# A change to a kernel

A Trainium2 kernel in raw Bass. Each change is traced through the code before it is run; then its result is given, and at the end why.

## The inputs

From the reference program:

~~~python
kernel_name = 'mk_early_fusion_d2_tok_img256_r4_4693ea'
~~~

The reference program's inputs, by name, type and shape:

~~~text
x: float32 [32, 64, 64, 3]
txt: float32 [32, 32, 64]
L0_tok_fc0_w: float32 [3, 32]
L0_tok_fc0_b: float32 [32]
L0_tok_sw0: float32 [32, 32, 20, 20]
L0_tok_cw0: float32 [32, 32]
L0_tok_cb0: float32 [32]
L0_tok_sw1: float32 [32, 32, 20, 20]
L0_tok_cw1: float32 [32, 32]
L0_tok_cb1: float32 [32]
L0_tok_sw2: float32 [32, 32, 20, 20]
L0_tok_cw2: float32 [32, 32]
L0_tok_cb2: float32 [32]
L0_tok_sw3: float32 [32, 32, 20, 20]
L0_tok_cw3: float32 [32, 32]
L0_tok_cb3: float32 [32]
L0_tok_fc1_w: float32 [32, 64]
L0_tok_fc1_b: float32 [64]
L0_tok_fc2_w: float32 [64, 1]
L0_tok_fc2_b: float32 [1]
L0_attn_Q: float32 [8, 64, 64]
L0_attn_E: float32 [8, 64, 64]
L0_ffn_router_w1: float32 [64, 32]
L0_ffn_router_b1: float32 [32]
L0_ffn_router_w2: float32 [32, 6]
L0_ffn_router_b2: float32 [6]
L0_ffn_expert_w1: float32 [6, 64, 64]
L0_ffn_expert_b1: float32 [6, 64]
L0_ffn_expert_w2: float32 [6, 64, 64]
L0_ffn_expert_b2: float32 [6, 64]
L0_ffn_expert_w3: float32 [6, 64, 64]
L0_ffn_expert_b3: float32 [6, 64]
L1_attn_W_fused: float32 [195, 64]
L1_attn_W0: float32 [64, 256]
L1_attn_W1: float32 [256, 64]
L1_attn_P0: float32 [64, 256]
L1_attn_P1: float32 [256, 64]
L1_ffn_gate_w: float32 [64, 8]
L1_ffn_gate_b: float32 [8]
L1_ffn_w1: float32 [8, 64, 256]
L1_ffn_b1: float32 [8, 256]
L1_ffn_w2: float32 [8, 256, 64]
L1_ffn_b2: float32 [8, 64]
~~~

## The kernel

This version passes the check below. Parts that the changes do not touch are left out, as marked.

~~~python
from contextlib import ExitStack
import numpy as np
import concourse.bass as bass
from concourse import mybir
F32 = mybir.dt.float32
ALU = mybir.AluOpType
ACT = mybir.ActivationFunctionType
AX = mybir.AxisListType
NB = 32
NT = 96
DM = 64
TOK = NB * NT
EPS = 1e-5
MAX_LR = 0.1
def bc(ap, *shape):
    return ap.broadcast_to(list(shape))
class Steps:
    def __init__(self, eng, sem, base=0):
        self.eng, self.sem, self.base, self.n = eng, sem, base, 0
    def mark(self, ins):
        ins.then_inc(self.sem, 1)
        self.n += 1
        return self.n
    def link(self, ins):
        self.mark(ins)
        self.eng.wait_ge(self.sem, self.base + self.n)
C = 32
S = 64
# ... lines 29 to 54 left out
def image_network(nc, x, h_out, ident, consts, fc0_w, fc0_b, sw, cw, cb, fc1_w, fc1_b, fc2_w, fc2_b):
    RING = 6
    PH = 8
    with ExitStack() as ctx:
        sb = lambda n, sh: ctx.enter_context(nc.sbuf_tensor("im_" + n, sh, F32))
        sem = lambda n: ctx.enter_context(nc.semaphore("im_" + n))
# ... lines 61 to 76 left out
        ring = ctx.enter_context(nc.psum_tensor("im_ring", [128, RING, 512], F32))
        acc = ctx.enter_context(nc.psum_tensor("im_acc", [128, 2, 512], F32))
        zeroed, loaded, cw_in, cw_turned, cw_ready = sem("zeroed"), sem("loaded"), sem("cw_in"), sem("cw_turned"), sem("cw_ready")
# ... lines 80 to 130 left out
        w_in, bias_in, xi_in = sem("w_in"), sem("bias_in"), [sem("xi_in0"), sem("xi_in1")]
        ho_ready, ho_stored = sem("ho_ready"), sem("ho_stored")
        FC0_FILLS, LAYER_FILLS, FC_FILLS = 4 * 9, 4 * 8 + 10 + 4 * 21, 4 * 10
        HALF_FILLS = FC0_FILLS + NL * LAYER_FILLS + FC_FILLS
        LAYER_ACC, HALF_ACC = 4 * PH, NL * 4 * PH + 4 * PH * 2
# ... lines 136 to 146 left out
        with nc.Block() as block:
            @block.sync
            def _(sp):
                for half in range(2):
                    base = half * HALF_FILLS
# ... lines 152 to 192 left out
            def _(pe):
# ... lines 194 to 254 left out
                for half in range(2):
# ... lines 256 to 261 left out
                    with pe.Fori(0, NL) as l:
                        f = Fills(at, l * LAYER_FILLS)
                        first, acc_base = f.n, acc_at + l * LAYER_ACC
# ... lines 265 to 322 left out
            def _(dve):
# ... lines 324 to 328 left out
                for half in range(2):
# ... lines 330 to 336 left out
                    with dve.Fori(0, NL) as l:
# ... lines 338 to 359 left out
                        def turned(g):
# ... lines 361 to 398 left out
def layernorm_transposed(nc, sems, turn, H, XN, sq, XT, ident):
    G = 4
    with ExitStack() as ctx:
        st = ctx.enter_context(nc.sbuf_tensor(f"ln_st{turn}", [NT, 8, NB], F32))
        ps = ctx.enter_context(nc.psum_tensor(f"ln_ps{turn}", [DM, 4, 512], F32))
        step, var_ready, root_ready, normed = sems["step"], sems["var_ready"], sems["root_ready"], sems["normed"]
        turned, copied_a, copied_v = sems["turned"], sems["copied_a"], sems["copied_v"]
# ... lines 406 to 448 left out
def linear_attention(nc, H, XT, ident, rows_in, Q, E):
    NH = 8
    with ExitStack() as ctx:
        sb = lambda n, sh: ctx.enter_context(nc.sbuf_tensor(n, sh, F32))
        pb = lambda n, sh: ctx.enter_context(nc.psum_tensor(n, sh, F32))
        sem = lambda n: ctx.enter_context(nc.semaphore(n))
# ... lines 455 to 467 left out
        HH = NH // 2 * NT
# ... lines 469 to 477 left out
        with nc.Block() as block:
# ... lines 479 to 487 left out
            def _(pool):
                P = nc.gpsimd
# ... lines 490 to 494 left out
                P.affine_select(out=causal[:, :], in_=causal[:, :], compare_op=ALU.is_ge, fill=0.0,
                                base=0, pattern=[[1, NT]], channel_multiplier=-1).then_inc(mask_ready, 1)
# ... lines 497 to 557 left out
            def _(dve):
# ... lines 559 to 567 left out
                def masked(k, n):
                    dve.wait_ge(om_done, n + 1)
                    dve.wait_ge(r_done, n + 1)
                    for h2 in range(2):
                        ins = V.tensor_tensor(om[:, k, 4 * h2:4 * h2 + 4, :], psO[0:NT, k, h2, 0:HH].rearrange("u (h t) -> u h t", h=4),
                                              bc(causal[:, :].unsqueeze(1), NT, 4, NT), ALU.mult)
                    ins.then_inc(om_ready, 1)
                def add(k, n):
# ... lines 576 to 586 left out
def top_two_experts(nc, H, XT, router_w1, router_b1, router_w2, router_b2, w1, b1, w2, b2, w3, b3):
    NE, RH, NP = 6, 32, 3
    G = 4
    N = G * NT
    NG = NB // G
    with ExitStack() as ctx:
        sb = lambda n, sh: ctx.enter_context(nc.sbuf_tensor("ff_" + n, sh, F32))
        pb = lambda n, sh: ctx.enter_context(nc.psum_tensor("ff_" + n, sh, F32))
        sem = lambda n: ctx.enter_context(nc.semaphore("ff_" + n))
# ... lines 596 to 604 left out
        first = sb("first", [NT, NB, NE])
# ... lines 606 to 621 left out
        step = sem("step")
# ... lines 623 to 627 left out
        with nc.Block() as block:
# ... lines 629 to 645 left out
            def _(pool):
                nc.gpsimd.memset(w2s[:, :, :], 0.0).then_inc(blocks_zero, 1)
                nc.gpsimd.memset(w3s[:, :, :], 0.0).then_inc(blocks_zero, 1)
                for e in range(NE):
                    ins = nc.gpsimd.memset(prio[:, e:e + 1], float(NE - e))
# ... lines 651 to 684 left out
            def _(act):
# ... lines 686 to 695 left out
                with act.Fori(0, NG) as g:
# ... lines 697 to 699 left out
                    for p in range(NP):
                        act.wait_ge(h2_done, NP * g + p + 1)
                        ins = nc.scalar.activation(h2[:, 0, p, :], psB[:, p, 0:N], ACT.Relu, bias=b2s[:, p:p + 1])
                        ins.then_inc(h2_ready, 1)
            @block.vector
            def _(dve):
# ... lines 706 to 738 left out
                with dve.Fori(0, NG) as g:
                    t = Steps(dve, vstep, g * (3 * G))
                    for j in range(G):
                        b, k = g * G + j, j % 2
                        dve.wait_ge(eo_done, G * g + j + 1)
                        V.tensor_tensor(eo[:, k, :], psC[:, k, 0:NE * DM], b3s[:, :], ALU.add).then_inc(eo_read, 1)
# ... lines 745 to 749 left out
def best_expert(nc, H, XT, ident, gate_w, gate_b, w1, b1, w2, b2):
# ... lines 751 to 753 left out
    G = 4
    N = G * NT
    NG = NB // G
    with ExitStack() as ctx:
        sb = lambda n, sh: ctx.enter_context(nc.sbuf_tensor("sw_" + n, sh, F32))
        pb = lambda n, sh: ctx.enter_context(nc.psum_tensor("sw_" + n, sh, F32))
        sem = lambda n: ctx.enter_context(nc.semaphore("sw_" + n))
# ... lines 761 to 784 left out
        centred, exp_ready, step = sem("centred"), sem("exp_ready"), sem("step")
        ch_ready, turned, taken, counted, back, gate_ready = sem("ch_ready"), sem("turned"), sem("taken"), sem("counted"), sem("back"), sem("gate_ready")
# ... lines 787 to 790 left out
        with nc.Block() as block:
# ... lines 792 to 803 left out
            def _(pool):
# ... lines 805 to 811 left out
                with pool.Fori(1, NG) as g:
                    pool.wait_ge(hid_done, NE * KT * g)
                    nc.gpsimd.tensor_copy(xs[:, :], XT[:, bass.ds(g * N, N)]).then_inc(staged, 1)
            @block.tensor
            def _(pe):
# ... lines 817 to 821 left out
                for g in range(NG):
# ... lines 823 to 826 left out
                    mm.then_inc(turned, 1)
# ... lines 828 to 863 left out
            def _(dve):
# ... lines 865 to 871 left out
                V.tensor_tensor(pr[:, :, :], lg, across(gb[:, :]), ALU.add).then_inc(lg_ready, 1)
                dve.wait_ge(lg_ready, 1)
                s.link(V.reduce_max(mx[:, 0, :], pr[:, :, :], AX.X))
                V.tensor_tensor(pr[:, :, :], pr[:, :, :], wide(mx[:, 0, :]), ALU.subtract).then_inc(centred, 1)
# ... lines 876 to 884 left out
                for g in range(NG):
                    dve.wait_ge(turned, g + 1)
# ... lines 887 to 895 left out
                with dve.Fori(0, NG) as g:
                    t = Steps(dve, vstep, g * (2 * G))
                    for n in range(1, NE * KT, 2):
# ... lines 899 to 901 left out
                        V.tensor_scalar(hid[:, n // KT, n % KT, :], psA[:, n % 4, 0:N], b1s[:, n // KT, n % KT:n % KT + 1], 0.0, ALU.add, ALU.max).then_inc(hid_v, 1)
                    for j in range(G):
                        b, k = g * G + j, j % 2
                        dve.wait_ge(eo_done, G * g + j + 2)
                        V.tensor_tensor(eo[:, k, :], psC[:, k, :], b2s[:, :], ALU.add).then_inc(eo_read, 1)
# ... lines 907 to 919 left out
FH = 256
NC = 16
NCH = NT // NC
QB = 8
HB = NB // 2
def memory_tensors(nc, ctx):
    sb = lambda n, sh: ctx.enter_context(nc.sbuf_tensor("mem_" + n, sh, F32))
    dr = lambda n, sh: nc.dram_tensor("mem_" + n + "_dram", sh, F32).ap()
    return dict(
# ... lines 929 to 931 left out
        z_base=sb("z_base", [128, 2, NB, NT]),
        w_bs=sb("w_bs", [128, NCH - 1, 4, NT]), g_bs=sb("g_bs", [128, NCH - 1, 4, NT]),
# ... lines 934 to 939 left out
        hist_h=dr("hist_h", [128, 2, NCH, NB, NC]), hist_dz=dr("hist_dz", [128, 2, NCH, NB, NC]),
# ... lines 941 to 943 left out
def memory_setup(nc, M, H, XT, ident, inject, W_fused, W0, W1, P0, P1):
    NQ = 3 * DM
    G = 4
    N = G * NT
    NG = NB // G
    with ExitStack() as ctx:
        sb = lambda n, sh: ctx.enter_context(nc.sbuf_tensor("ms_" + n, sh, F32))
        pb = lambda n, sh: ctx.enter_context(nc.psum_tensor("ms_" + n, sh, F32))
        sem = lambda n: ctx.enter_context(nc.semaphore("ms_" + n))
# ... lines 953 to 957 left out
        sg = sb("sg", [NT, 2, 2, NQ])
# ... lines 959 to 965 left out
        loaded, turned, taken = sem("loaded"), sem("turned"), sem("taken")
        k_stored = sem("k_stored")
        step, zeroed = sem("step"), sem("zeroed")
# ... lines 969 to 977 left out
        with nc.Block() as block:
# ... lines 979 to 1004 left out
            def _(pool):
                nc.gpsimd.memset(M["b0"][:, :, :, :], 0.0).then_inc(zeroed, 1)
            @block.tensor
            def _(pe):
# ... lines 1009 to 1011 left out
                T(psT[0:DM, 0, 128:128 + NQ + 3 - 128], wf[0:NQ + 3 - 128, 1, :], ident[0:NQ + 3 - 128, 0:NQ + 3 - 128]).then_inc(turned, 1)
# ... lines 1013 to 1016 left out
                mm.then_inc(turned, 1)
# ... lines 1018 to 1031 left out
                for what in range(4):
                    if what == 3:
                        pe.wait_ge(made, MADE["w"])
                    for g in range(NG if what != 2 else NG // 2):
# ... lines 1036 to 1044 left out
                        mm.then_inc(turned, 1)
# ... lines 1046 to 1062 left out
                pe.wait_ge(made, MADE["base"])
# ... lines 1064 to 1068 left out
            def _(act):
# ... lines 1070 to 1074 left out
                for j in range(NB // 2):
# ... lines 1076 to 1078 left out
                    A(sg[:, j % 2, :, :].rearrange("t a c -> t (a c)"), psF[:, j % 2, 0:2 * NQ], ACT.Sigmoid).then_inc(act_done, 1)
                act.wait_ge(made, MADE["sq"])
                A(nrm[:, 1, :], nrm[:, 0, :], ACT.Sqrt).then_inc(act_done, 1)
                for j in range(12):
                    act.wait_ge(pe_done, GATES + NB // 2 + NG + j + 1)
                    A(M["z_base"][:, j // 6, :, :].rearrange("p b t -> p (b t)")[:, j % 6 * 512:(j % 6 + 1) * 512], psG[:, j % 2, :], ACT.Copy).then_inc(act_done, 1)
                act.wait_ge(act_done, ROOT + 12)
            @block.vector
            def _(dve):
# ... lines 1088 to 1091 left out
                dve.wait_ge(zeroed, 1)
                for b2 in range(2):
                    ins = V.tensor_tensor(M["b0"][:, :, b2, b2 * DM:(b2 + 1) * DM], w1[:, :, :], p1[:, :, :], ALU.add)
                ins.then_inc(made, 1)
                dve.wait_ge(turned, 1)
                s.link(V.tensor_copy(wft[:, :, :].rearrange("d a c -> d (a c)")[:, 0:NQ + 3], psT[0:DM, 0, 0:NQ + 3]))
                V.tensor_copy(gcol[:, :, :], bc(wft[:, 1, NQ - 128:NQ - 128 + 3].unsqueeze(2), DM, 3, 128)).then_inc(made, 1)
                dve.wait_ge(turned, 2)
                for b2 in range(2):
                    h = slice(b2 * DM, (b2 + 1) * DM)
                    ins = V.tensor_copy(M["b0t"][h, :], psT[h, 1, b2 * FH:(b2 + 1) * FH])
                s.link(ins)
                for j in range(NB // 2):
                    dve.wait_ge(act_done, GATES + j + 1)
                    V.tensor_tensor(fp[:, 2 * j:2 * j + 2, :], psF[:, j % 2, 0:2 * NQ].rearrange("t (a c) -> t a c", a=2), sg[:, j % 2, :, :], ALU.mult).then_inc(fp_ready, 1)
# ... lines 1107 to 1109 left out
                for a in range(2):
                    sq = work[0:NT, :, 0:DM]
                    s.link(V.tensor_tensor(sq, qk[:, :, a, :], qk[:, :, a, :], ALU.mult))
                    ins = V.reduce_sum(nrm[:, 0, a * NB:(a + 1) * NB], sq, AX.X)
                    if a == 0:
                        s.link(ins)
                ins.then_inc(made, 1)
# ... lines 1117 to 1125 left out
                for a in range(2):
                    ins = V.tensor_tensor(qk[:, :, a, :], qk[:, :, a, :], bc(nrm[:, 1, a * NB:(a + 1) * NB].unsqueeze(2), NT, NB, DM), ALU.mult)
                ins.then_inc(made, 1)
# ... lines 1129 to 1145 left out
                for what in range(4):
                    for g in range(NG if what != 2 else NG // 2):
                        dve.wait_ge(turned, n + 1)
                        src = psT[:, n % 4, 0:N]
                        if what < 2:
                            ins = V.tensor_copy((kT, qT)[what][:, g * N:(g + 1) * N], src[0:DM])
                        elif what == 2:
                            ins = V.tensor_copy(M["v_y"][:, g * G:(g + 1) * G, :].rearrange("p b t -> p (b t)"), src)
                        else:
                            ins = V.tensor_copy(by_chunk(eta)[:, g * G:(g + 1) * G], src[0:NT].rearrange("t (b c s) -> t b c s", b=G, s=NC))
                        ins.then_inc(taken, 1)
# ... lines 1157 to 1172 left out
                for m in range(2 * (NCH - 1)):
                    dve.wait_ge(bs_turned, m + 1)
                    V.tensor_copy((M["w_bs"], M["g_bs"])[m % 2][:, m // 2, :, :].rearrange("p q t -> p (q t)"), psT[:, m % 4, 0:4 * NT]).then_inc(bs_ready, 1)
                dve.wait_ge(bs_ready, 2 * (NCH - 1))
BF16 = mybir.dt.bfloat16
PAIRS = ((0, 0), (0, 1), (1, 0), (1, 1), (0, 2), (2, 0))
def memory_scan(nc, M, H_room, hist_y, ident, cols_in, rows_in, own_in):
    GW = QB * NC
    with ExitStack() as ctx:
        sb = lambda n, sh: ctx.enter_context(nc.sbuf_tensor("sc_" + n, sh, F32))
        sem = lambda n: ctx.enter_context(nc.semaphore("sc_" + n))
        bf = lambda n, sh: ctx.enter_context(nc.sbuf_tensor("sc_" + n, sh, BF16))
        h_t, dy_t = bf("h_t", [128, NCH - 1, 3, 4, FH]), bf("dy_t", [128, NCH - 1, 3, 2, 128])
        h_f, dy_f = bf("h_f", [128, NCH - 1, 3, 2, NB * NC]), bf("dy_f", [128, NCH - 1, 3, HB * NC])
        b0_f, b0_t = bf("b0_f", [128, 3, 2, 2, 128]), bf("b0_t", [128, 3, FH])
        h_now, dy_now = bf("h_now", [128, 2, 3, 4 * QB]), bf("dy_now", [128, 2, 3, 2 * QB])
        dz_t = sb("dz_t", [128, 4, FH])
        hist_h, hist_dz = sb("hist_h", [128, 2, 2, NB, NC]), sb("hist_dz", [128, 2, 2, NB, NC])
        g_mask = sb("g_mask", [128, NCH - 1, 4, QB, NC])
        wm = sb("wm", [128, 2, 2, NCH - 1, 2 * QB])
        own = sb("own", [128, QB])
        coef, coef_rest = sb("coef", [128, 2, NCH - 1, 2 * QB]), sb("coef_rest", [128, 2, NCH - 1, 2 * QB])
        coef_y, coef_h = bf("coef_y", [128, 2, 3, NCH - 1, 2 * QB]), bf("coef_h", [128, 2, 3, NCH - 1, 2 * QB])
        room = H_room[:, :, :].rearrange("p b d -> p (b d)")
        prod, z_prod = (room[:, n * 1024:(n + 1) * 1024].rearrange("p (g a x) -> p g a x", g=2, a=2) for n in range(2))
        dy_rest = sb("dy_rest", [128, 2 * GW])
        now_rest = sb("now_rest", [128, 2, 4 * QB])
        y_prod = sb("y_prod", [128, 2, GW])
# ... lines 1201 to 1207 stand in the diff
        ps = ctx.enter_context(nc.psum_tensor("sc_ps", [128, 8, 512], F32))
        score_h = lambda g: ps[:, g, 0:(NCH - 1) * 2 * QB].rearrange("p (c j) -> p c j", c=NCH - 1)
        score_y = lambda g: ps[:, g, 128:128 + (NCH - 1) * 2 * QB].rearrange("p (c j) -> p c j", c=NCH - 1)
        first_y = lambda g: ps[:, g, 256:256 + QB]
        first_h = lambda g: ps[:, g, 320:320 + 4 * QB]
        hh = lambda g: ps[:, 2 + g, 0:GW]
        yy = lambda g: ps[:, 2 + g, GW:3 * GW]
        past_y = lambda g: ps[:, 4 + g, 0:2 * QB]
        past_h = lambda g: ps[:, 4 + g, 64:64 + 4 * QB]
        quads = lambda x: x.rearrange("p (a c b) -> p a c b", a=2, c=2)
        h_at = lambda x, g, c, i: x[:, :, c % 2, :, bass.ds(i, 1)].rearrange("p a (c b) s -> p a c (b s)", c=2)[:, :, :, QB * g:QB * (g + 1)]
        y_at = lambda g, c, i: hist_y[:, c, QB * g:QB * (g + 1), bass.ds(i, 1)].rearrange("p b s -> p (b s)")
        cols_at = lambda x, g, t: x[:, QB * g:QB * (g + 1), bass.ds(t, 1)].rearrange("p b s -> p (b s)")
        chunk = lambda x, a, g, c: x[:, a, c % 2, :, :].rearrange("p (c b) s -> p c b s", c=2)[:, :, QB * g:QB * (g + 1), :]
        both = lambda x, g, c: x[:, :, c % 2, :, :].rearrange("p a (c b) s -> p a c (b s)", c=2)[:, :, :, GW * g:GW * (g + 1)]
        w_in, g_rows_in = [sem("w_in0"), sem("w_in1")], [sem("g_in0"), sem("g_in1")]
        parts_ready, split_ready, hi_ready, rest_ready, mid_ready, dumped = sem("parts_ready"), sem("split_ready"), sem("hi_ready"), sem("rest_ready"), sem("mid_ready"), [sem("dumped0"), sem("dumped1")]
        ones_in, zeroed, step = sem("ones_in"), sem("zeroed"), sem("step")
# ... lines 1226 to 1232 stand in the diff
            slot = hist_h[:, :, s, :, :].rearrange("p a b s -> p a (b s)")
            yield slot, lambda w: h_f[:, c - 1, w, :, :], room[:, 0:1024].rearrange("p (a x) -> p a x", a=2)
            yield (ps[:, 0:2, :].rearrange(flat), lambda w: h_t[:, c - 1, w, :, :].rearrange(flat), room[:, 1024:2048])
            yield (hist_y[:, c - 1, :, :].rearrange(flat), lambda w: dy_f[:, c - 1, w, :], y_prod[:, :, :].rearrange(flat))
            yield ps[:, 4, 0:2 * GW], lambda w: dy_t[:, c - 1, w, :, :].rearrange(flat), dy_rest[:, :]
        with nc.Block() as block:
            @block.sync
            def _(sp):
                sp.dma_start(cols[:, :, :], cols_in).then_inc(ones_in, 16)
                sp.dma_start(rows_[:, :, :], rows_in).then_inc(ones_in, 16)
                sp.dma_start(own[:, :], own_in).then_inc(ones_in, 16)
                for c in range(NCH):
                    def rows(k, t, turn):
                        if turn is not None:
                            sp.wait_ge(yw_ready, 2 * turn)
                            sp.wait_ge(z_ready, 2 * turn)
                        for b2 in range(2):
                            sp.dma_start(w_row[b2 * DM:(b2 + 1) * DM, k, :],
                                         M["w_rows"][bass.ds(t, 1), c, b2 * HB:(b2 + 1) * HB, :].rearrange("t b s -> t (b s)").broadcast_to([DM, HB * NC])).then_inc(w_in[k], 16)
                        sp.dma_start(g_row[:, k, :], M["g_rows"][bass.ds(t, 1), c, :, :].rearrange("t b s -> t (b s)").broadcast_to([128, NB * NC])).then_inc(g_rows_in[k], 16)
                    if c == 0:
                        for k in range(2):
                            rows(k, k, None)
                        with sp.Fori(1, NC // 2) as i:
                            for k in range(2):
                                rows(k, 2 * i + k, 2 * i + k - 1)
                    else:
                        with sp.Fori(0, NC // 2) as i:
                            for k in range(2):
                                rows(k, c * NC + 2 * i + k, c * NC + 2 * i + k - 1)
                for n in range(2):
                    sp.wait_ge(dumped[n], 16 * NCH)
            @block.gpsimd
            def _(pool):
                P = nc.gpsimd
                for t in (hist_h, hist_dz):
                    P.memset(t[:, :, :, :, :], 0.0).then_inc(zeroed, 1)
                P.memset(hist_y[:, :, :, :], 0.0).then_inc(zeroed, 1)
                P.memset(dy_pad[:, :, :, :], 0.0).then_inc(zeroed, 1)
                P.memset(dy_now[:, :, :, :], 0.0).then_inc(zeroed, 1)
# ... lines 1273 to 1304 stand in the diff
                def dump(c):
                    for n, x in (("h", hist_h), ("dz", hist_dz)):
                        nc.scalar.dma_start(M["hist_" + n][:, :, c, :, :], x[:, :, c % 2, :, :]).then_inc(dumped[c % 2], 16)
                act.wait_ge(ones_in, 48)
                for c in range(NCH):
                    if c >= 1:
                        n = 4 * (c - 1)
                        act.wait_ge(dz_ready, 2 * c * NC)
                        dump(c - 1)
                        for j, (src, parts, rest) in enumerate(split_work(c)):
                            if j in (1, 3):
                                act.wait_ge(turned, 5 * (c - 1) + (2 if j == 1 else 5))
                            A(parts(0), src, ACT.Copy).then_inc(hi_ready, 1)
                        for j, (src, parts, rest) in enumerate(split_work(c)):
                            act.wait_ge(rest_ready, n + j + 1)
                            A(parts(1), rest, ACT.Copy).then_inc(mid_ready, 1)
                        act.wait_ge(base_done, c * (2 * NCH - 1 - c) // 2)
                    with act.Fori(0, NC // 2) as i:
                        for k in range(2):
                            for g in range(2):
                                act.wait_ge(z_ready, 2 * (c * NC + 2 * i + k) + g + 1)
                                A(sg[:, g, :], z[:, g, :], ACT.Sigmoid).then_inc(sg_ready, 1)
                        if c < NCH - 1:
                            A(g_mask[:, c:NCH - 1, :, bass.ds(i, 1), :].rearrange("p c q b t -> p c q (b t)"),
                              M["g_bs"][:, c, :, (c + 1) * NC:NT].rearrange("p q (c t) -> p c q t", t=NC), ACT.Copy,
                              scale=own[:, bass.ds(i, 1)]).then_inc(g_masked, 1)
                act.wait_ge(dz_ready, 2 * NT)
                dump(NCH - 1)
            @block.tensor
            def _(pe):
# ... lines 1335 to 1337 left out
                for c in range(NCH):
                    if c >= 1:
                        pe.wait_ge(dz_ready, 2 * c * NC)
                        for n, x in ((0, hist_h), (2, hist_dz)):
                            for q in range(4):
# ... lines 1343 to 1345 left out
                                if q % 2 == 1:
                                    mm.then_inc(turned, 1)
                        for g in range(2):
                            mm = T(ps[:, 4, g * 128:(g + 1) * 128], hist_y[:, c - 1, g * QB:(g + 1) * QB, :].rearrange("p b s -> p (b s)"), ident[:, :])
                        mm.then_inc(turned, 1)
# ... lines 1351 to 1362 left out
                    with pe.Fori(0, NC) as i:
                        t = c * NC + i
                        def forward_scores(g):
# ... lines 1366 to 1375 left out
                            pe.wait_ge(prod_ready, 2 * t + g + 1)
# ... lines 1377 to 1386 left out
                        def backward_scores(g):
# ... lines 1388 to 1395 left out
                            pe.wait_ge(yprod_ready, 2 * t + g + 3)
                            for b2 in range(2):
                                mm = MM(yy(g)[:, b2 * GW:(b2 + 1) * GW], rows_[:, b2, :], y_prod[:, g, :], start=True, stop=True)
                            mm.then_inc(yy_done, 1)
                        def backward_past(g):
                            if c >= 1:
                                pe.wait_ge(coef_ready, 4 * (t - NC) + 2 + g + 1)
                                for a in range(2):
                                    for b2 in range(2):
                                        o = (2 * a + b2) * QB
                                        for n, (cc, (w, m)) in enumerate((cc, p) for cc in range(c) for p in PAIRS):
                                            mm = MM(past_h(g)[:, o:o + QB], h_t[:, cc, w, 2 * b2 + g, a * 128:(a + 1) * 128], coef_h[:, g, m, cc, b2 * QB:(b2 + 1) * QB],
# ... lines 1408 to 1413 left out
                        forward_past(1)
                        backward_past(0)
                        backward_scores(1)
                        backward_past(1)
            @block.vector
            def _(dve):
                V = nc.vector
                V.sem_inc(yprod_ready, 2)
                s = Steps(dve, step)
                for parts, x, left in ((lambda w: b0_f[:, w, :, :, :].rearrange("p a c m -> p (a c m)"), M["b0"][:, :, :, :].rearrange("p a c m -> p (a c m)"), room[:, 0:512]),
                                       (lambda w: b0_t[:, w, :], M["b0t"][:, :], room[:, 1024:1024 + FH])):
                    s.link(V.tensor_copy(parts(0), x))
                    V.tensor_tensor(parts(1), x, parts(0), ALU.subtract)
                    s.link(V.tensor_tensor(left, x, parts(0), ALU.subtract))
                    s.link(V.tensor_tensor(parts(2), left, parts(1), ALU.subtract))
# ... lines 1429 to 1445 stand in the diff
                        full, rest = coef[:, g, 0:c, :], coef_rest[:, g, 0:c, :]
                        V.tensor_tensor(hi, score(g)[:, 0:c, :], wm[:, k, g, 0:c, :], ALU.mult)
                        s.mark(V.tensor_tensor(full, score(g)[:, 0:c, :], wm[:, k, g, 0:c, :], ALU.mult))
                        beside[0]()
                        dve.wait_ge(step, s.base + s.n)
                        V.tensor_tensor(mid, full, hi, ALU.subtract)
                        s.mark(V.tensor_tensor(rest, full, hi, ALU.subtract))
                        beside[1]()
                        dve.wait_ge(step, s.base + s.n)
                        V.tensor_tensor(lo, rest, mid, ALU.subtract).then_inc(coef_ready, 1)
                        beside[2]()
                    def silu(s, g, t, i):
                        dve.wait_ge(sg_ready, 2 * t + g + 1)
                        V.tensor_tensor(h_at(hist_h, g, c, i), quads(z[:, g, :]), quads(sg[:, g, :]), ALU.mult).then_inc(h_ready, 1)
                        hi, mid, lo = (h_now[:, g, w, :] for w in range(3))
                        V.tensor_tensor(hi, z[:, g, :], sg[:, g, :], ALU.mult).then_inc(step, 1)
                        s.n += 1
                        dve.wait_ge(step, s.base + s.n)
                        dve.wait_ge(h_ready, 2 * t + g + 1)
                        V.tensor_tensor(quads(mid), h_at(hist_h, g, c, i), quads(hi), ALU.subtract)
                        s.link(V.tensor_tensor(quads(now_rest[:, g, :]), h_at(hist_h, g, c, i), quads(hi), ALU.subtract))
                        V.tensor_tensor(lo, now_rest[:, g, :], mid, ALU.subtract).then_inc(parts_ready, 1)
                    def output(s, g, t, k):
                        dve.wait_ge(scores_done, 4 * t + g + 1)
                        def scaled():
                            for b2 in range(2):
                                h, o = slice(b2 * DM, (b2 + 1) * DM), b2 * HB + g * QB
                                ins = V.scalar_tensor_tensor(pred[h, g, :], first_y(g)[h], 2.0 / DM, M["c_f"][h, o:o + QB, bass.ds(t, 1)].rearrange("p b s -> p (b s)"), ALU.mult, ALU.mult)
                            s.mark(ins)
                        def minus_v():
                            s.mark(V.scalar_tensor_tensor(off[:, g, :], cols_at(M["v_y"], g, t), -2.0 / DM, pred[:, g, :], ALU.mult, ALU.add))
                        def this_chunk():
                            dve.wait_ge(hh_done, 2 * t + g + 1)
                            dve.wait_ge(yw_ready, 2 * t + g + 1)
                            s.mark(V.tensor_tensor(y_prod[:, g, :], hh(g), y_w[:, g, :], ALU.mult))
                        if c >= 1:
                            dve.wait_ge(wm_ready, 2 * (t - NC) + g + 1)
                            weigh(s, coef_y, score_h, g, k, (scaled, minus_v, this_chunk))
                        else:
                            scaled()
                            dve.wait_ge(step, s.base + s.n)
                            minus_v()
                            this_chunk()
                        dve.wait_ge(step, s.base + s.n)
                        s.link(V.reduce_sum(ysum[:, g, :], y_prod[:, g, :].rearrange("p (b s) -> p b s", s=NC), AX.X))
                    def output_end(s, g, t, i):
                        if c >= 1:
                            dve.wait_ge(past_y_done, 2 * (t - NC) + g + 1)
                            for b2 in range(2):
                                h = slice(b2 * DM, (b2 + 1) * DM)
                                ins = V.scalar_tensor_tensor(rest[h, g, :], past_y(g)[h, b2 * QB:(b2 + 1) * QB], 2.0 / DM, off[h, g, :], ALU.mult, ALU.add)
                        else:
                            ins = V.tensor_copy(rest[:, g, :], off[:, g, :])
                        s.link(ins)
                        for b2 in range(2):
                            h = slice(b2 * DM, (b2 + 1) * DM)
                            V.scalar_tensor_tensor(dy_pad[h, g, b2, :], ysum[h, g, :], 2.0 / DM, rest[h, g, :], ALU.mult, ALU.add)
                            V.scalar_tensor_tensor(dy_now[h, g, 0, b2 * QB:(b2 + 1) * QB], ysum[h, g, :], 2.0 / DM, rest[h, g, :], ALU.mult, ALU.add)
                        V.scalar_tensor_tensor(y_at(g, c, i), ysum[:, g, :], 2.0 / DM, rest[:, g, :], ALU.mult, ALU.add).then_inc(dy_ready, 1)
                        dve.wait_ge(dy_ready, 2 * t + g + 1)
                        full = dy_pad[:, g, :, :].rearrange("p c b -> p (c b)")
                        V.tensor_tensor(dy_now[:, g, 1, :], full, dy_now[:, g, 0, :], ALU.subtract)
                        s.mark(V.tensor_tensor(now_rest[:, g, 0:2 * QB], full, dy_now[:, g, 0, :], ALU.subtract))
                        V.tensor_tensor(y_prod[:, g, :].rearrange("p (b s) -> p b s", s=NC), y_w[:, g, :].rearrange("p (b s) -> p b s", s=NC),
# ... lines 1510 to 1536 stand in the diff
                            dve.wait_ge(turned, 5 * (c - 1) + 3 + n)
                            V.tensor_copy(dz_t[:, 2 * n:2 * n + 2, :].rearrange("p g f -> p (g f)"), ps[:, 2 + n, :]).then_inc(dz_kept, 1)
                        n = 4 * (c - 1)
                        for j, (src, parts, left) in enumerate(split_work(c)):
                            dve.wait_ge(hi_ready, n + j + 1)
                            V.tensor_tensor(left, src, parts(0), ALU.subtract).then_inc(rest_ready, 1)
                        for j, (src, parts, left) in enumerate(split_work(c)):
                            dve.wait_ge(mid_ready, n + j + 1)
                            dve.wait_ge(rest_ready, n + j + 1)
                            ins = V.tensor_tensor(parts(2), left, parts(1), ALU.subtract)
                        ins.then_inc(split_ready, 1)
                        dve.wait_ge(split_ready, c + 1)
                        for cc in range(c, NCH):
                            n = (c - 1) * (2 * NCH - c) // 2 + cc - c
                            dve.wait_ge(base_done, n + 1)
                            for a in range(2):
                                part = M["z_base"][:, a, :, cc * NC:(cc + 1) * NC]
                                V.tensor_tensor(part, part, ps[:, 6 + a, :].rearrange("p (b s) -> p b s", s=NC), ALU.add).then_inc(base_added, 1)
# ... lines 1555 to 1565 stand in the diff
                        t = c * NC + i
                        s = Steps(dve, step, start + KP + i * ks)
# ... lines 1568 to 1588 stand in the diff
                    for k in range(2):
                        one_step(c * NC // 2 + NC // 2 - 1, k, NC - 2 + k, k == 1)
                    dve.wait_ge(dz_ready, 2 * (c + 1) * NC)
def memory_outputs(nc, M, H, hist_y, ident):
    NS = 4
    NR = HB // 2
    with ExitStack() as ctx:
        sb = lambda n, sh: ctx.enter_context(nc.sbuf_tensor("mo_" + n, sh, F32))
        sem = lambda n: ctx.enter_context(nc.semaphore("mo_" + n))
        hist_h, hist_dz = sb("hist_h", [128, 2, NCH, NB, NC]), sb("hist_dz", [128, 2, NCH, NB, NC])
        hist_in = sem("hist_in")
        kq = sb("kq", [DM, NS, 3, NT])
        w = sb("w", [NT, NS, NT])
        cn = sb("cn", [128, NS, NT])
        dz, hs = sb("dz", [128, NS, 2, NT]), sb("hs", [128, NS, 2, NT])
# ... lines 1604 to 1607 left out
        sg, hq, hqc = (sb(n, [128, NS, 2, NT]) for n in ("sg", "hq", "hqc"))
        psA = ctx.enter_context(nc.psum_tensor("mo_psA", [128, NS, 512], F32))
        psB = ctx.enter_context(nc.psum_tensor("mo_psB", [128, NS, 512], F32))
# ... lines 1611 to 1617 left out
        with nc.Block() as block:
            @block.sync
            def _(sp):
                sp.dma_start(hist_dz[:, :, :, :, :], M["hist_dz"]).then_inc(hist_in, 16)
                sp.dma_start(hist_h[:, :, :, :, :], M["hist_h"]).then_inc(hist_in, 16)
# ... lines 1623 to 1636 left out
            def _(pool):
                P = nc.gpsimd
                P.tensor_copy(dy[:, :, :].rearrange("p b (c s) -> p c b s", s=NC), hist_y[:, :, :, :]).then_inc(dy_rowed, 1)
                def stage(i, k):
                    b = batch(i, k)
                    P.tensor_copy(dz[:, k, :, :].rearrange("p a (c s) -> p a c s", s=NC), hist_dz[:, :, :, bass.ds(b, 1), :].rearrange("p a c b s -> p a c (b s)"))
                    P.tensor_copy(hs[:, k, :, :].rearrange("p a (c s) -> p a c s", s=NC), hist_h[:, :, :, bass.ds(b, 1), :].rearrange("p a c b s -> p a c (b s)")).then_inc(staged, 1)
                def scale(i, k):
                    pool.wait_ge(hq_ready, NS * i + k + 1)
                    P.tensor_tensor(hqc[:, k, :, :], hq[:, k, :, :], bc(cn[:, k:k + 1, :], 128, 2, NT), ALU.mult).then_inc(hqc_ready, 1)
# ... lines 1647 to 1696 left out
            def _(act):
                with act.Fori(0, NR) as i:
# ... lines 1699 to 1701 left out
                    for k in range(NS):
                        act.wait_ge(z_done, NS * i + k + 1)
                        nc.scalar.activation(sg[:, k, :, :], zq(k), ACT.Sigmoid).then_inc(sg_ready, 1)
            @block.vector
            def _(dve):
# ... lines 1707 to 1712 left out
                with dve.Fori(0, NR) as i:
# ... lines 1714 to 1716 left out
                    for k in range(NS):
                        dve.wait_ge(sg_ready, NS * i + k + 1)
                        V.tensor_tensor(hq[:, k, :, :], zq(k), sg[:, k, :, :], ALU.mult).then_inc(hq_ready, 1)
# ... lines 1720 to 1722 left out
                    for k in range(NS):
                        dve.wait_ge(out_done, NS * i + k + 1)
                        row = H[:, bass.ds(batch(i, k), 1), :].rearrange("t b d -> t (b d)")
                        V.tensor_tensor(row, row, psB[0:NT, k, 256:256 + DM], ALU.add).then_inc(added, 1)
                dve.wait_ge(added, NB + NS)
def early_fusion(nc, out, A):
    with ExitStack() as ctx:
        sb = lambda n, sh: ctx.enter_context(nc.sbuf_tensor(n, sh, F32))
# ... lines 1731 to 1765 left out
        with ExitStack() as mem:
            M = memory_tensors(nc, mem)
# ... lines 1768 to 1771 left out
            msb = lambda n, sh: mem.enter_context(nc.sbuf_tensor(n, sh, F32))
            hist_y = msb("hist_y", [128, NCH, HB, NC])
# ... lines 1774 to 1809 left out
~~~

## The check

Each version is built for the chip and then run in the instruction-level simulator with its race detector on. The run must end, and the outputs must be finite and agree with the reference within bounds. A version can fail by a data race, a semaphore race, a deadlock, NaN or inf, wrong values, a read of memory that it has not written, or a refusal by the build. The simulator fills memory that was never written with NaN and refuses most reads of bytes that still belong to an earlier tile. The race detector takes semaphore waits and drains, with what follows from them, as order. Queue order serves between TensorE's matmuls and transposes, except in the row-tile case below; on another engine it does not order a compute instruction's write after an earlier compute instruction's read, whatever the distance. It also counts as data races, when nothing orders them, two engines on one PSUM bank and 32-partition quadrant, reads included; two matmuls from different row tiles of one tiling mode into one bank and quadrant; and two Pool instructions in which different Q7 cores both read or both write the same 16 partitions, the cores being counted from each operand's start partition. A wait on an engine's compute instruction covers its earlier compute instructions. Most reads of SBUF or PSUM bytes last written under another tensor's name are refused, padding included.

## Change 1, to the kernel above

~~~diff
--- before.py
+++ after.py
@@ -1201,7 +1201,7 @@
         y_w = sb("y_w", [128, 2, GW])
         w_row = sb("w_row", [128, 2, HB * NC])
         g_row = sb("g_row", [128, 2, NB * NC])
-        zsum, z, sg, slope, hs, hg, first_part, dh, dh2 = (sb(n, [128, 2, 4 * QB]) for n in ("zsum", "z", "sg", "slope", "hs", "hg", "first_part", "dh", "dh2"))
+        zsum, z_before, z, sg, slope, hs, hg, first_part, dh, dh2 = (sb(n, [128, 2, 4 * QB]) for n in ("zsum", "z_before", "z", "sg", "slope", "hs", "hg", "first_part", "dh", "dh2"))
         pred, off, ysum, rest = (sb(n, [128, 2, QB]) for n in ("pred", "off", "ysum", "rest"))
         dy_pad = sb("dy_pad", [128, 2, 2, QB])
         cols, rows_ = sb("cols", [128, 2, 128]), sb("rows", [128, 2, 128])
@@ -1226,7 +1226,7 @@
         z_ready, sg_ready, h_ready, slope_ready = sem("z_ready"), sem("sg_ready"), sem("h_ready"), sem("slope_ready")
         scores_done, coef_ready, prod_ready, hh_done, past_y_done = (sem(n) for n in ("scores_done", "coef_ready", "prod_ready", "hh_done", "past_y_done"))
         yw_ready, dy_ready, yprod_ready, yy_done, past_h_done = (sem(n) for n in ("yw_ready", "dy_ready", "yprod_ready", "yy_done", "past_h_done"))
-        dz_ready, pool_step, wm_ready = sem("dz_ready"), sem("pool_step"), sem("wm_ready")
+        zprod_ready, dz_ready, pool_step, wm_ready = sem("zprod_ready"), sem("dz_ready"), sem("pool_step"), sem("wm_ready")
         turned, h_kept, dz_kept, base_done, base_added, g_masked = (sem(n) for n in ("turned", "h_kept", "dz_kept", "base_done", "base_added", "g_masked"))
         def split_work(c):
             s, flat = (c - 1) % 2, "p a x -> p (a x)"
@@ -1273,32 +1273,48 @@
                 pool.wait_ge(zeroed, 5)
                 pool.wait_ge(ones_in, 48)
                 for c in range(NCH):
-                    with pool.Fori(0, NC // 2) as i:
+                    pool.wait_ge(g_rows_in[0], (c * NC // 2) * 16 + 16)
+                    if c >= 2:
+                        pool.wait_ge(zeroed, 5 + c - 1)
+                    def one_step(i, k, last):
+                        t = c * NC + 2 * i + k
+                        if c >= 1:
+                            pool.wait_ge(dz_ready, 2 * t - 2)
+                            for g in range(2):
+                                ins = P.tensor_tensor(wm[:, k, g, 0:c, :].rearrange("p c (q b) -> p c q b", q=2),
+                                                      bc(M["w_bs"][:, 0:c, :, bass.ds(t, 1)].rearrange("p c (q h) t -> p c q (h t)", q=2)[:, :, :, g:g + 1], 128, c, 2, QB),
+                                                      bc(own[:, :].unsqueeze(1).unsqueeze(1), 128, c, 2, QB), ALU.mult)
+                                ins.then_inc(wm_ready, 1)
+                        pool.wait_ge(w_in[k], (c * NC + 2 * i) * 16 + 32)
+                        for g in range(2):
+                            pool.wait_ge(yprod_ready, 2 * t + g + 1)
+                            P.tensor_tensor(y_w[:, g, :], w_row[:, k, g * GW:(g + 1) * GW],
+                                            hist_y[:, c, g * QB:(g + 1) * QB, :].rearrange("p b s -> p (b s)"), ALU.mult).then_inc(yw_ready, 1)
+                        for g in range(2):
+                            pool.wait_ge(h_ready, 2 * t + g + 1)
+                            for a in range(2):
+                                ins = P.tensor_tensor(prod[:, g, a, :].rearrange("p (c b s) -> p c b s", c=2, s=NC), chunk(hist_h, a, g, c),
+                                                      bc(hist_h[:, a, c % 2, :, bass.ds(2 * i + k, 1)].rearrange("p (c b) s -> p c b s", c=2)[:, :, QB * g:QB * (g + 1), :], 128, 2, QB, NC), ALU.mult)
+                            ins.then_inc(prod_ready, 1)
+                            h = h_at(hist_h, g, c, 2 * i + k)
+                            P.tensor_tensor(quads(hg[:, g, :]), h, quads(sg[:, g, :]), ALU.mult)
+                            P.tensor_tensor(quads(hs[:, g, :]), h, quads(sg[:, g, :]), ALU.add).then_inc(pool_step, 1)
+                            pool.wait_ge(pool_step, 2 * t + g + 1)
+                            P.tensor_tensor(slope[:, g, :], hs[:, g, :], hg[:, g, :], ALU.subtract).then_inc(slope_ready, 1)
+                        if not last:
+                            pool.wait_ge(g_rows_in[1 - k], (c * NC // 2 + i + k) * 16 + 16)
+                            for g in range(2):
+                                P.tensor_tensor(z_prod[:, g, :, :].rearrange("p a (c x) -> p a c x", c=2), both(hist_dz, g, c),
+                                                bc(g_row[:, 1 - k, :].rearrange("p (c x) -> p c x", c=2)[:, :, GW * g:GW * (g + 1)].unsqueeze(1), 128, 2, 2, GW), ALU.mult).then_inc(zprod_ready, 1)
+                    with pool.Fori(0, NC // 2 - 1) as i:
                         for k in range(2):
-                            t = c * NC + 2 * i + k
-                            if c >= 1:
-                                pool.wait_ge(dz_ready, 2 * t - 2)
-                                for g in range(2):
-                                    ins = P.tensor_tensor(wm[:, k, g, 0:c, :].rearrange("p c (q b) -> p c q b", q=2),
-                                                          bc(M["w_bs"][:, 0:c, :, bass.ds(t, 1)].rearrange("p c (q h) t -> p c q (h t)", q=2)[:, :, :, g:g + 1], 128, c, 2, QB),
-                                                          bc(own[:, :].unsqueeze(1).unsqueeze(1), 128, c, 2, QB), ALU.mult)
-                                    ins.then_inc(wm_ready, 1)
-                            pool.wait_ge(w_in[k], (c * NC + 2 * i) * 16 + 32)
-                            for g in range(2):
-                                pool.wait_ge(yprod_ready, 2 * t + g + 1)
-                                P.tensor_tensor(y_w[:, g, :], w_row[:, k, g * GW:(g + 1) * GW],
-                                                hist_y[:, c, g * QB:(g + 1) * QB, :].rearrange("p b s -> p (b s)"), ALU.mult).then_inc(yw_ready, 1)
-                            for g in range(2):
-                                pool.wait_ge(h_ready, 2 * t + g + 1)
-                                for a in range(2):
-                                    ins = P.tensor_tensor(prod[:, g, a, :].rearrange("p (c b s) -> p c b s", c=2, s=NC), chunk(hist_h, a, g, c),
-                                                          bc(hist_h[:, a, c % 2, :, bass.ds(2 * i + k, 1)].rearrange("p (c b) s -> p c b s", c=2)[:, :, QB * g:QB * (g + 1), :], 128, 2, QB, NC), ALU.mult)
-                                ins.then_inc(prod_ready, 1)
-                                h = h_at(hist_h, g, c, 2 * i + k)
-                                P.tensor_tensor(quads(hg[:, g, :]), h, quads(sg[:, g, :]), ALU.mult)
-                                P.tensor_tensor(quads(hs[:, g, :]), h, quads(sg[:, g, :]), ALU.add).then_inc(pool_step, 1)
-                                pool.wait_ge(pool_step, 2 * t + g + 1)
-                                P.tensor_tensor(slope[:, g, :], hs[:, g, :], hg[:, g, :], ALU.subtract).then_inc(slope_ready, 1)
+                            one_step(i, k, False)
+                    for k in range(2):
+                        one_step(NC // 2 - 1, k, k == 1)
+                    if 1 <= c < NCH - 1:
+                        pool.wait_ge(dumped[(c - 1) % 2], 32 * ((c - 1) // 2 + 1))
+                        pool.wait_ge(turned, 5 * c)
+                        P.memset(hist_dz[:, :, (c + 1) % 2, :, :], 0.0).then_inc(zeroed, 1)
             @block.scalar
             def _(act):
                 A = nc.scalar.activation
@@ -1429,17 +1445,18 @@
                 V.sem_inc(split_ready, 1)
                 K0 = s.n
                 dve.wait_ge(zeroed, 5)
-                KS, KP, K1 = 36, 6, 10
+                KS, KP, K1, KL = 38, 2, 10, 8
                 for c in range(NCH):
-                    def hidden(s, g, t, k, turn):
+                    base_at = lambda g, t: M["z_base"][:, :, :, bass.ds(t, 1)].rearrange("p a (c b) s -> p a c (b s)", c=2)[:, :, :, QB * g:QB * (g + 1)]
+                    def hidden_before(s, g, t):
+                        dve.wait_ge(zprod_ready, 2 * (t - c - 1) + g + 1)
+                        s.link(V.reduce_sum(zsum[:, g, :], z_prod[:, g, :, :].rearrange("p a (b s) -> p (a b) s", s=NC), AX.X))
+                        s.mark(V.tensor_tensor(quads(z_before[:, g, :]), quads(zsum[:, g, :]), base_at(g, t), ALU.add))
+                    def hidden(s, g, t, i, k, turn):
                         dve.wait_ge(g_rows_in[k], turn * 16 + 16)
-                        V.tensor_tensor(z_prod[:, g, :, :].rearrange("p a (c x) -> p a c x", c=2), both(hist_dz, g, c),
-                                        bc(g_row[:, k, :].rearrange("p (c x) -> p c x", c=2)[:, :, GW * g:GW * (g + 1)].unsqueeze(1), 128, 2, 2, GW), ALU.mult).then_inc(step, 1)
-                        s.n += 1
-                        dve.wait_ge(step, s.base + s.n)
-                        s.link(V.reduce_sum(zsum[:, g, :], z_prod[:, g, :, :].rearrange("p a (b s) -> p (a b) s", s=NC), AX.X))
-                        zb = M["z_base"][:, :, :, bass.ds(t, 1)].rearrange("p a (c b) s -> p a c (b s)", c=2)[:, :, :, QB * g:QB * (g + 1)]
-                        V.tensor_tensor(quads(z[:, g, :]), quads(zsum[:, g, :]), zb, ALU.add).then_inc(z_ready, 1)
+                        weight = g_row[:, k, :].rearrange("p (b s) -> p b s", s=NC)[:, :, bass.ds(i, 1)].rearrange("p (c b) s -> p c (b s)", c=2)[:, :, QB * g:QB * (g + 1)]
+                        s.link(V.tensor_tensor(quads(zsum[:, g, :]), h_at(hist_dz, g, c, i), bc(weight.unsqueeze(1), 128, 2, 2, QB), ALU.mult))
+                        V.tensor_tensor(z[:, g, :], z_before[:, g, :], zsum[:, g, :], ALU.add).then_inc(z_ready, 1)
                     def weigh(s, parts, score, g, k, beside=()):
                         beside = [*beside, *[lambda: None] * 3]
                         hi, mid, lo = (parts[:, g, w, 0:c, :] for w in range(3))
@@ -1510,27 +1527,33 @@
                                         bc(hist_y[:, c, QB * g:QB * (g + 1), bass.ds(i, 1)], 128, QB, NC), ALU.mult).then_inc(yprod_ready, 1)
                         dve.wait_ge(step, s.base + s.n)
                         V.tensor_tensor(dy_now[:, g, 2, :], now_rest[:, g, 0:2 * QB], dy_now[:, g, 1, :], ALU.subtract).then_inc(parts_ready, 1)
-                    def gradient_scores(s, g, t, k):
+                    def gradient_scores(s, g, t, k, beside=()):
                         dve.wait_ge(scores_done, 4 * t + 2 + g + 1)
+                        beside = [*beside, *[lambda: None] * 2]
                         def first():
                             cf = M["c_f"][:, :, bass.ds(t, 1)].rearrange("p (c b) s -> p c (b s)", c=2)[:, :, QB * g:QB * (g + 1)]
                             V.tensor_tensor(quads(first_part[:, g, :]), quads(first_h(g)), bc(cf.unsqueeze(1), 128, 2, 2, QB), ALU.mult)
+                            beside[0]()
                         if c >= 1:
-                            weigh(s, coef_h, score_y, g, k, (first,))
+                            weigh(s, coef_h, score_y, g, k, (first, beside[1]))
                         else:
                             first()
-                    def gradient(s, g, t, i):
+                            beside[1]()
+                    def gradient_chunk(s, g, t):
                         dve.wait_ge(yy_done, 2 * t + g + 1)
                         s.link(V.tensor_tensor(prod[:, g, :, :].rearrange("p a (c x) -> p a c x", c=2), both(hist_h, g, c),
                                                bc(yy(g).rearrange("p (c x) -> p c x", c=2).unsqueeze(1), 128, 2, 2, GW), ALU.mult))
                         s.link(V.reduce_sum(dh[:, g, :], prod[:, g, :, :].rearrange("p a (b s) -> p (a b) s", s=NC), AX.X))
-                        s.link(V.tensor_tensor(dh2[:, g, :], dh[:, g, :], first_part[:, g, :], ALU.add))
-                        d = dh2
+                    def add_first(s, g, t):
+                        s.mark(V.tensor_tensor(dh2[:, g, :], dh[:, g, :], first_part[:, g, :], ALU.add))
+                    def add_past(s, g, t):
                         if c >= 1:
                             dve.wait_ge(past_h_done, 2 * (t - NC) + g + 1)
-                            s.link(V.tensor_tensor(dh[:, g, :], dh2[:, g, :], past_h(g), ALU.add))
-                            d = dh
+                            s.mark(V.tensor_tensor(dh[:, g, :], dh2[:, g, :], past_h(g), ALU.add))
+                    def gradient_end(s, g, t, i):
                         dve.wait_ge(slope_ready, 2 * t + g + 1)
+                        dve.wait_ge(step, s.base + s.n)
+                        d = dh if c >= 1 else dh2
                         V.tensor_tensor(h_at(hist_dz, g, c, i), quads(d[:, g, :]), quads(slope[:, g, :]), ALU.mult).then_inc(dz_ready, 1)
                     if c >= 1:
                         for n in range(2):
@@ -1555,11 +1578,12 @@
                         dve.wait_ge(base_added, 2 * n + 2)
                     if c >= 2:
                         dve.wait_ge(dumped[c % 2], 32 * (c // 2))
+                        dve.wait_ge(zeroed, 5 + c - 1)
                     ks = KS if c >= 1 else KS - K1
-                    start = K0 + (0 if c == 0 else NC * (KS - K1) + (c - 1) * NC * KS)
+                    start = K0 + (0 if c == 0 else NC * (KS - K1) - KL + KP + (c - 1) * (NC * KS - KL + KP))
                     s = Steps(dve, step, start)
                     for g in range(2):
-                        hidden(s, g, c * NC, 0, c * NC // 2)
+                        V.tensor_copy(quads(z[:, g, :]), base_at(g, c * NC)).then_inc(z_ready, 1)
                     silu(s, 0, c * NC, 0)
                     assert s.n == KP, s.n
                     def one_step(turn, k, i, last):
@@ -1568,21 +1592,29 @@
                         silu(s, 1, t, i)
                         output(s, 0, t, k)
                         output_end(s, 0, t, i)
+                        if not last:
+                            hidden_before(s, 0, t + 1)
                         output(s, 1, t, k)
                         gradient_scores(s, 0, t, k)
+                        if not last:
+                            hidden_before(s, 1, t + 1)
                         output_end(s, 1, t, i)
-                        gradient(s, 0, t, i)
+                        gradient_chunk(s, 0, t)
+                        gradient_scores(s, 1, t, k, (lambda: add_first(s, 0, t), lambda: add_past(s, 0, t)))
+                        gradient_end(s, 0, t, i)
                         if not last:
                             dve.wait_ge(dz_ready, 2 * t + 1)
-                            hidden(s, 0, t + 1, 1 - k, turn + k)
-                        gradient_scores(s, 1, t, k)
-                        if not last:
+                            hidden(s, 0, t + 1, i, 1 - k, turn + k)
                             silu(s, 0, t + 1, i + 1)
-                        gradient(s, 1, t, i)
+                        gradient_chunk(s, 1, t)
+                        add_first(s, 1, t)
+                        dve.wait_ge(step, s.base + s.n)
+                        add_past(s, 1, t)
+                        gradient_end(s, 1, t, i)
                         if not last:
                             dve.wait_ge(dz_ready, 2 * t + 2)
-                            hidden(s, 1, t + 1, 1 - k, turn + k)
-                        assert s.n == ks - (KP if last else 0), s.n
+                            hidden(s, 1, t + 1, i, 1 - k, turn + k)
+                        assert s.n == ks - (KL if last else 0), s.n
                     with dve.Fori(0, NC // 2 - 1) as j:
                         for k in range(2):
                             one_step(c * NC // 2 + j, k, 2 * j + k, False)
~~~

### Trace

1. The diff, hunk by hunk.
- Tensors: adds SBUF `z_before` [128,2,32] fp32, 256 bytes per partition.
- Semaphores: adds `zprod_ready`.
- Pool: the body becomes `one_step`, with a loop of 7 trips plus a tail. New waits on `g_rows_in`, the `z_prod` products moved here, and a memset of one `hist_dz` slot.
- DVE: constants `KS, KP, K1, KL = 38, 2, 10, 8`. `hidden` is split into `hidden_before` and `hidden`.
- DVE: `gradient_scores` takes `beside`. `gradient` is split into `gradient_chunk`, `add_first`, `add_past`, `gradient_end`.
- DVE: new `zeroed` wait, new `start`, and `z` at a chunk start is a copy of `z_base`.
- DVE: the order inside `one_step` changes.

2. Do the step counts agree?
- A step with c>=1, in order: silu(1) 2, output(0) 6, output_end(0) 2, hidden_before(0) 2, output(1) 6, gradient_scores(0) 2, hidden_before(1) 2, output_end(1) 2.
- Then gradient_chunk(0) 2, gradient_scores(1) 2+1+1, hidden(0) 1, silu(0) 2, gradient_chunk(1) 2, add_first and add_past 2, hidden(1) 1.
- The sum is 38, which is `KS`.
- At c=0 four `weigh` calls (8) and two add_past (2) drop out, giving 28, so `K1`=10 holds.
- The last step omits 4+2+2=8=`KL`. The prefix is one silu, 2=`KP`.
- A chunk totals KP+16*ks-KL, which is what `start` adds. Both asserts hold.

3. `zprod_ready`. Pool makes 15 pairs per chunk. Before step t=16c+i there are 2(15c+i)=2(t-c). DVE calls `hidden_before(s, g, t + 1)`, waiting for 2(t-c)+g+1. At t=0 that is 1 and 2. At t=14 it is 29 and 30. At t=16, c=1, it is 31 and 32. All exact.

4. `g_rows_in` counts. Row t+1 sits in slot 1-k.
- At k=0 it is entry 8c+i of slot 1. At k=1 it is entry 8c+i+1 of slot 0. The Pool wait `(c * NC // 2 + i + k) * 16 + 16` fits both.
- SP sends row t+1 after `yw_ready` and `z_ready` reach 2t, both met before Pool's products of step t. No cycle here.
- Row 16c is no longer read. Is its DMA still ordered before row 16c+2 overwrites the slot? Pool waits `(c * NC // 2) * 16 + 16` at the chunk head, then its y_w increments bring `yw_ready` to 2(16c+1), which SP awaits. Ordered. Two row DMAs of one slot are also never in flight together, so full counts mean landed data.

5. Can a row DMA overwrite `g_row` while Pool reads it? Row t' waits `z_ready` 2(t'-1), so z(t'-2) is done. That z follows `hidden_before`, which waited for the Pool products using row t'-2. DVE's own read of `weight` is linked before z. Covered.

6. Pool reads all of `both(hist_dz, g, c)` at step t. Is dz(t-1) visible? Both `h_ready` waits of step t come first. silu(1,t) follows `dve.wait_ge(dz_ready, 2 * t + 2)` of the previous step, so yes. Does DVE's write of slot i at step t race the read? `gradient_end(g)` comes after `hidden_before(g)`, which waited for `zprod_ready`. The last step of a chunk has no product. No race.

7. `z_prod` reuse. Pool's write at step t+1 follows `h_ready` 2(t+1)+2, while the reduce of step t was linked by DVE earlier. At a chunk change `split_work` puts remainders into `room[:, 1024:2048]`. ACT's read is awaited through `mid_ready` and DVE's through `split_ready`, both before the new h. The opening use for `b0_t` is linked. The bytes keep one tensor name.

8. Values. z(t+1) was the sum over the chunk. Now Pool's products are taken while slot i is supposed to be zero, and `hidden` adds weight(i)*dz(t). A stale slot i would add a wrong term, so is it zero?
- Chunks 0 and 1 use the initial memset.
- For chunk 2 Pool clears slot 0 at the end of chunk 1, for chunk 3 slot 1 at the end of chunk 2, and so on to chunk 5, cleared at c=4.
- At a chunk's first step z is only `z_base`, as no dz of that chunk exists.

9. The memset's order. `dumped[(c-1)%2]` >= 32*((c-1)//2+1): c=1 gives 32, c=3 gives 64, matching two DMAs per dump. `turned` >= 5c covers PE's transposes, three groups giving 2+2+1 per chunk. DVE and Pool then wait `zeroed` 5+c-1: at c=2 it is 6 and one extra increment exists; at c=5 it is 9 with four extras. The dump and the transposes occur at the head of chunk c, so the wait cannot hang.

10. DVE hazards. The Trainium skill's Vector engine page says the drain after every DVE op does not make a same-engine read after write safe, so each pair needs a wait or an explicit drain.
- `z_before` reads a linked `zsum`. Its mark is covered by later waits before `hidden` rewrites `zsum`.
- `z` reads a linked `zsum`. The next write of `z_before` or `zsum` follows `sg_ready`, which ACT gives after `z_ready`.
- In gradient_scores(1), `first` writes `first_part[1]` while add_first reads `first_part[0]`, made much earlier. Different bytes.
- add_past reads `dh2` after weigh's middle wait, which includes add_first's mark. It overwrites `dh` after the same wait. At c=0 it does nothing.
- gradient_end waits on the full count. For g=1 an explicit step wait separates add_first from add_past.
- Next writes of `dh` and `dh2` follow `dz_ready`.

11. Deadlock and PSUM. add_past(0) waits `past_h_done` after gradient_scores(1) already awaited backward_scores(1). PE issues backward_past(0) before that, needing only the third coef increment. The orders of `coef_ready`, `parts_ready` and `z_ready` stay the same. DVE reads bank 1 then bank 4 while PE may write bank 3. Banks 0, 2 and 4 of step t+1 need silu(0,t+1) or later coefficients as far as printed; the start of forward_scores is left out. It was equally gated by h parts before, and gradient_scores(1) still precedes silu(0).

12. Pool reuse. `wm[k]` waits dz 2t-2, still after both gradient_scores of t-2. `slope`, `hg`, `hs` and `sg` are freed through slope_ready, then dz, then the next z or h. All Pool operands start at partition 0 in SBUF, so each Q7 core keeps its own partitions. The shapes [128,2,2,128] match on all three operands, and `bc(weight.unsqueeze(1), 128, 2, 2, QB)` gives [128,2,2,8]. Growth is 256 bytes and one semaphore; the total cannot be formed.

13. Weighing. No fault was found. The riskiest access is Pool's whole-chunk read of `hist_dz` beside DVE's slot write, closed by `dve.wait_ge(zprod_ready, 2 * (t - c - 1) + g + 1)`; the stale-slot risk is closed by the memset and `zeroed`. The forecast is a pass, with residual doubt over space and unseen PE waits.

Verdict before the run: it passes the check (chance of passing: 87 in 100).

### Result

The version passed the check.

## Why change 1 passed

A near version failed with a data race:

~~~text
RaceCondition: Single-core race (core 0)
WRITE(sc_g_row) without proper synchronization with prior op WRITE(sc_g_row) that updates sc_g_in0 to 16, but this WRITE only waited on sc_g_in0 >= 0. Both are SDMA packets (numbered per (queue, engine) ring, over the whole run, in the order their producers registered them): prior is packets on HWDGE queue of SP (qSPDynamicHW) engines 0,1,2,3,4,5,6,7,8,9,10,11,12,13,14,15 (#96 on engine 0); current is packets on HWDGE queue of SP (qSPDynamicHW) engines 0,1,2,3,4,5,6,7,8,9,10,11,12,13,14,15 (#102 on engine 0): same ring (engine 0), but no packet from #96 up to (not including) #102 carries DMB o [cut]
[cut]
~~~

From that version to this one:

~~~diff
--- before.py
+++ after.py
@@ -1274,4 +1274,5 @@
                 pool.wait_ge(ones_in, 48)
                 for c in range(NCH):
+                    pool.wait_ge(g_rows_in[0], (c * NC // 2) * 16 + 16)
                     if c >= 2:
                         pool.wait_ge(zeroed, 5 + c - 1)
~~~

The place most easily broken is row 16c of `g_row`. Before, the chunk's first `hidden` waited `turn * 16 + 16` on slot 0. Now z there is `V.tensor_copy(quads(z[:, g, :]), base_at(g, c * NC))`, so nobody reads that row, yet SP still loads it and later loads row 16c+2 into the same slot. That later DMA waits only on `yw_ready` and `z_ready`.

The only differing line, `pool.wait_ge(g_rows_in[0], (c * NC // 2) * 16 + 16)`, puts row 16c's completion before Pool's y_w products. SP's `sp.wait_ge(yw_ready, 2 * turn)`, 2 at c=0, then carries it to row 2's load. Without the line the run reports WRITE(sc_g_row) after the WRITE that takes `sc_g_in0` to 16, known only as >= 0: likely rows 0 and 2. The message states the rule that decides: two writes on one ring need a wait. The Trainium skill's DMA page agrees that one engine or queue does not order DMAs.

Slot 1 needs no such line, because row 16c+1 is still awaited through `g_rows_in[1 - k]`. The other new risk, a stale `hist_dz` slot in Pool's whole-chunk product, is closed by the memset and both `zeroed` waits.

On a chip. No chip run of this version is shown, and a pass in the simulator leaves that open.

The trace in hindsight. The forecast was right. Step 4 decided it: it asked about the unread row 16c and closed it with the line the near version lacks. The last step named the `hist_dz` read as riskiest instead, but its closing line holds. The recount gives 38 steps, 28 at c=0, 8 omitted and 2 in the prefix; `zprod_ready` 1 and 2 at t=0, 31 and 32 at t=16; `zeroed` 6 at c=2 and 9 at c=5. Step 11 rested partly on the left-out start of `forward_scores`, and the space total could not be formed. The pass settles both for the build and simulator.

To carry over. When a change stops reading a buffer that a DMA still fills, check that some wait on that DMA's full count still comes before the next DMA into the same slot; the removed reader's wait may have been the only one.
